# Reordering of the last image pairs' work on the Pool, PE, DVE and ACT engines of a ViT tower kernel, with the two norm2 output buffers exchanged and a Gelu table preload added

A Trainium2 kernel in raw Bass, reviewed for correctness before it was run.

## The reference

~~~python
import numpy as np
import jax
import jax.numpy as jnp
def _softmax(x, axis=-1):
    return jax.nn.softmax(x, axis=axis)
def _gelu(x):
    return jax.nn.gelu(x, approximate=True)
def _silu(x):
    return jax.nn.silu(x)
def _sigmoid(x):
    return jax.nn.sigmoid(x)
def _layernorm(x, axis=-1, eps=1e-05):
    m = jnp.mean(x, axis=axis, keepdims=True)
    v = jnp.var(x, axis=axis, keepdims=True)
    return (x - m) / jnp.sqrt(v + eps)
def _scatter_add(tgt, idx, src, axis=0):
    return tgt.at[idx].add(src)
def _segment_sum(src, seg, n):
    return jax.ops.segment_sum(src, seg, n)
kernel_name = 'mk_vit_tower_cls_d1_tok_img768_r4_34ed23'
def setup_inputs(seed: int=0):
    np.random.seed(seed)
    _w = jnp.asarray
    def _rec_inputs():
        import jax
        import jax.numpy as jnp
        _rk = jax.random.key(seed)
        x = -0.00016672 + 0.999947 * jax.random.normal(jax.random.fold_in(_rk, 1), (16, 128, 128, 3), jnp.float32)
        cls_tok = 0.02 * jax.random.normal(jax.random.fold_in(_rk, 5), (1, 1, 192), jnp.float32)
        return (x, cls_tok)
    x, cls_tok = _rec_inputs()
    def _L0_tok_setup():
        import jax, jax.numpy as jnp
        import numpy as np
        PATCH = 16
        D_MODEL = 192
        def _patchify(imgs, p):
            B, H, Wd, C = imgs.shape
            nh, nw = (H // p, Wd // p)
            x = imgs.reshape(B, nh, p, nw, p, C)
            x = x.transpose(0, 1, 3, 2, 4, 5)
            return x.reshape(B, nh * nw, p * p * C)
        key = jax.random.key(seed)
        k1, k2 = jax.random.split(key)
        B, H, W_, C = (64, 96, 96, 3)
        imgs = jax.random.normal(k1, (B, H, W_, C), dtype=jnp.float32)
        patch_dim = PATCH * PATCH * C
        W = jax.random.normal(k2, (patch_dim, D_MODEL), dtype=jnp.float32) * (1.0 / np.sqrt(patch_dim))
        b = jnp.zeros((D_MODEL,), dtype=jnp.float32)
        return {'imgs': imgs, 'W': W, 'b': b}
    _L0_tok_all = _L0_tok_setup()
    _L0_tok_in = {k: v for k, v in _L0_tok_all.items() if k in ('W', 'b')}
    del _L0_tok_all
    def _L0_attn_setup():
        import jax, jax.numpy as jnp
        import numpy as np
        D_IN = 192
        N_HEADS = 12
        HEAD_DIM = 192 // N_HEADS
        B, S = (4, 512)
        key = jax.random.key(seed)
        ks = jax.random.split(key, 10)
        sc = 0.02
        x = jax.random.normal(ks[0], (B, S, D_IN), dtype=jnp.float32)
        Wq = jax.random.normal(ks[1], (N_HEADS, D_IN, HEAD_DIM), dtype=jnp.float32) * sc
        Wk = jax.random.normal(ks[2], (N_HEADS, D_IN, HEAD_DIM), dtype=jnp.float32) * sc
        Wv = jax.random.normal(ks[3], (N_HEADS, D_IN, HEAD_DIM), dtype=jnp.float32) * sc
        bq = jax.random.normal(ks[4], (N_HEADS, HEAD_DIM), dtype=jnp.float32) * sc
        bk = jax.random.normal(ks[5], (N_HEADS, HEAD_DIM), dtype=jnp.float32) * sc
        bv = jax.random.normal(ks[6], (N_HEADS, HEAD_DIM), dtype=jnp.float32) * sc
        Wo = jax.random.normal(ks[7], (N_HEADS * HEAD_DIM, N_HEADS * HEAD_DIM), dtype=jnp.float32) * sc
        bo = jax.random.normal(ks[8], (N_HEADS * HEAD_DIM,), dtype=jnp.float32) * sc
        return {'x': x, 'Wq': Wq, 'Wk': Wk, 'Wv': Wv, 'bq': bq, 'bk': bk, 'bv': bv, 'Wo': Wo, 'bo': bo}
    _L0_attn_all = _L0_attn_setup()
    _L0_attn_in = {k: v for k, v in _L0_attn_all.items() if k in ('Wq', 'Wk', 'Wv', 'bq', 'bk', 'bv', 'Wo', 'bo')}
    del _L0_attn_all
    def _L0_ffn_setup():
        import jax, jax.numpy as jnp
        import numpy as np
        EPS = 1e-06
        def l2_normalize(x, axis):
            norm = jnp.sqrt(jnp.square(x).sum(axis=axis, keepdims=True))
            return x * (1.0 / (norm + EPS))
        key = jax.random.key(seed)
        ks = jax.random.split(key, 8)
        b, m, d = (32, 256, 192)
        n, p = (8, 4)
        h = d // 8
        X = jax.random.normal(ks[0], (b, m, d), dtype=jnp.float32)
        std_slot = float(np.sqrt(2.0 / (d + n * p)))
        slot_params = jax.random.normal(ks[1], (d, n, p), dtype=jnp.float32) * std_slot
        scale = jnp.ones((), dtype=jnp.float32)
        W_down = jax.random.normal(ks[2], (n, d, h), dtype=jnp.float32) * float(np.sqrt(1.0 / d))
        b_down = jnp.zeros((n, h), dtype=jnp.float32)
        W_up = jax.random.normal(ks[3], (n, h, d), dtype=jnp.float32) * float(np.sqrt(1.0 / h))
        b_up = jnp.zeros((n, d), dtype=jnp.float32)
        return {'X': X, 'slot_params': slot_params, 'scale': scale, 'W_down': W_down, 'b_down': b_down, 'W_up': W_up, 'b_up': b_up}
    _L0_ffn_all = _L0_ffn_setup()
    _L0_ffn_in = {k: v for k, v in _L0_ffn_all.items() if k in ('slot_params', 'scale', 'W_down', 'b_down', 'W_up', 'b_up')}
    del _L0_ffn_all
    return {'x': x, 'cls_tok': cls_tok, 'L0_tok_W': _L0_tok_in['W'], 'L0_tok_b': _L0_tok_in['b'], 'L0_attn_Wq': _L0_attn_in['Wq'], 'L0_attn_Wk': _L0_attn_in['Wk'], 'L0_attn_Wv': _L0_attn_in['Wv'], 'L0_attn_bq': _L0_attn_in['bq'], 'L0_attn_bk': _L0_attn_in['bk'], 'L0_attn_bv': _L0_attn_in['bv'], 'L0_attn_Wo': _L0_attn_in['Wo'], 'L0_attn_bo': _L0_attn_in['bo'], 'L0_ffn_slot_params': _L0_ffn_in['slot_params'], 'L0_ffn_scale': _L0_ffn_in['scale'], 'L0_ffn_W_down': _L0_ffn_in['W_down'], 'L0_ffn_b_down': _L0_ffn_in['b_down'], 'L0_ffn_W_up': _L0_ffn_in['W_up'], 'L0_ffn_b_up': _L0_ffn_in['b_up']}
def reference(x, cls_tok, L0_tok_W, L0_tok_b, L0_attn_Wq, L0_attn_Wk, L0_attn_Wv, L0_attn_bq, L0_attn_bk, L0_attn_bv, L0_attn_Wo, L0_attn_bo, L0_ffn_slot_params, L0_ffn_scale, L0_ffn_W_down, L0_ffn_b_down, L0_ffn_W_up, L0_ffn_b_up):
    import jax
    import jax.numpy as jnp
    def _L0_tok_ref(imgs, W, b):
        import jax, jax.numpy as jnp
        import numpy as np
        PATCH = 16
        D_MODEL = 192
        def _patchify(imgs, p):
            B, H, Wd, C = imgs.shape
            nh, nw = (H // p, Wd // p)
            x = imgs.reshape(B, nh, p, nw, p, C)
            x = x.transpose(0, 1, 3, 2, 4, 5)
            return x.reshape(B, nh * nw, p * p * C)
        x = _patchify(imgs, PATCH)
        return jnp.einsum('bnd,de->bne', x, W) + b
    def _L0_attn_ref(x, Wq, Wk, Wv, bq, bk, bv, Wo, bo):
        import jax, jax.numpy as jnp
        import numpy as np
        D_IN = 192
        N_HEADS = 12
        HEAD_DIM = 192 // N_HEADS
        B, S = (4, 512)
        b, n, _ = x.shape
        q = jnp.einsum('bnd,hdk->bhnk', x, Wq) + bq[None, :, None, :]
        k = jnp.einsum('bnd,hdk->bhnk', x, Wk) + bk[None, :, None, :]
        v = jnp.einsum('bnd,hdk->bhnk', x, Wv) + bv[None, :, None, :]
        scores = jnp.einsum('bhqk,bhsk->bhqs', q, k)
        causal = jnp.tril(jnp.ones((n, n), dtype=bool))
        scores = jnp.where(causal[None, None, :, :], scores, -jnp.inf)
        scale = 1.0 / jnp.sqrt(jnp.asarray(HEAD_DIM, dtype=scores.dtype))
        weights = jax.nn.softmax(scores * scale, axis=-1)
        ctx = jnp.einsum('bhqs,bhsk->bhqk', weights, v)
        ctx = ctx.transpose(0, 2, 1, 3).reshape(b, n, N_HEADS * HEAD_DIM)
        return ctx @ Wo + bo
    def _L0_ffn_ref(X, slot_params, scale, W_down, b_down, W_up, b_up):
        import jax, jax.numpy as jnp
        import numpy as np
        EPS = 1e-06
        def l2_normalize(x, axis):
            norm = jnp.sqrt(jnp.square(x).sum(axis=axis, keepdims=True))
            return x * (1.0 / (norm + EPS))
        b, m, d = X.shape
        _, n, p = slot_params.shape
        Xn = l2_normalize(X, axis=-1)
        sp = l2_normalize(slot_params, axis=1) * scale
        logits = jnp.einsum('bmd,dnp->bmnp', Xn, sp)
        D = jax.nn.softmax(logits, axis=1)
        C = jax.nn.softmax(logits.reshape(b, m, n * p), axis=2).reshape(b, m, n, p)
        X_tilde = jnp.einsum('bmd,bmnp->bnpd', Xn, D)
        H = jax.nn.gelu(jnp.einsum('bnpd,ndh->bnph', X_tilde, W_down) + b_down[None, :, None, :], approximate=False)
        Y_tilde = jnp.einsum('bnph,nhd->bnpd', H, W_up) + b_up[None, :, None, :]
        Y = jnp.einsum('bnpd,bmnp->bmd', Y_tilde, C)
        return Y
    h = _L0_tok_ref(x, L0_tok_W, L0_tok_b)
    h = jnp.concatenate([jnp.broadcast_to(cls_tok, (h.shape[0], 1, h.shape[2])), h], axis=1)
    h = h + _L0_attn_ref(_layernorm(h, axis=-1), L0_attn_Wq, L0_attn_Wk, L0_attn_Wv, L0_attn_bq, L0_attn_bk, L0_attn_bv, L0_attn_Wo, L0_attn_bo)
    h = h + _L0_ffn_ref(_layernorm(h, axis=-1), L0_ffn_slot_params, L0_ffn_scale, L0_ffn_W_down, L0_ffn_b_down, L0_ffn_W_up, L0_ffn_b_up)
    return h
_drawn_inputs = setup_inputs
def setup_inputs(seed=0):
    import zlib
    import numpy as np
    out = dict(_drawn_inputs(seed))
    spreads = {'L0_tok_b': (0.0, 0.1), 'L0_ffn_b_down': (0.0, 0.419), 'L0_ffn_b_up': (0.0, 0.1)}
    factors = {'cls_tok': 4.011,
     'L0_attn_Wq': 8.0,
     'L0_attn_Wk': 8.0,
     'L0_attn_bq': 62.227,
     'L0_attn_bk': 64.0,
     'L0_attn_bv': 8.0,
     'L0_attn_bo': 2.668,
     'L0_ffn_slot_params': 8.0,
     'L0_ffn_W_down': 8.0,
     'L0_ffn_W_up': 2.984}
    for name, (base, spread) in spreads.items():
        noise = np.random.default_rng([zlib.crc32(name.encode()), seed]).standard_normal(out[name].shape)
        drawn = base * np.exp(spread * noise) if base else spread * noise
        out[name] = jnp.asarray(drawn.astype(out[name].dtype))
    for name, factor in factors.items():
        out[name] = (out[name] * factor).astype(out[name].dtype)
    return out
~~~

## The kernel before

This version passed the check below.

Parts that the change does not touch are left out, as marked.

~~~python
from contextlib import ExitStack
import concourse.bass as bass
from concourse import mybir
F32 = mybir.dt.float32
BF16 = mybir.dt.bfloat16
ALU = mybir.AluOpType
ACT = mybir.ActivationFunctionType
AX = mybir.AxisListType
B, NPATCH, D, PIX = 16, 64, 192, 768
HEADS, HD = 12, 16
TOK = NPATCH + 1
EXPERTS, SLOTS, HID = 8, 4, 24
NS = EXPERTS * SLOTS
PAIRS = B // 2
KC = 2
DC = D // KC
PC = PIX // 128
HC = HEADS // KC
HP = HEADS // 2
HPC = HP // KC
VW = 2 * HD + 2
QW = 32
NG = EXPERTS // 4
GROUPS = B // 4
EARLY_IMAGES = B - 4
ACT_HEADS = 3
SM_SCALE = HD ** -0.5
LN_EPS = 1e-5
L2_EPS = 1e-6
MASKED = -1e30
FIELDS_A = [("cls", D), ("btok", D), ("bq", KC), ("bk", KC), ("scale", 1)]
FIELDS_B = [("wq", KC * D), ("wk", KC * D), ("wv", KC * D)]
FIELDS_D = [("bo", D), ("bv", D)]
FIELDS_C = [("wo", KC * D), ("slots", KC * NS), ("wdown", KC * EXPERTS * QW), ("wup", NG * D), ("bdown", NG), ("bup", D)]
# ... lines 35 to 42 left out
def vit_tower_kernel(nc, xt, wtok, pack_a, pack_b, pack_d, pack_c, out_tok, out_cls):
    with ExitStack() as ctx:
        def sb(name, shape, dt=F32):
            return ctx.enter_context(nc.sbuf_tensor(name, shape, dt))
        def sem(name):
            return ctx.enter_context(nc.semaphore(name))
# ... lines 49 to 104 left out
        ln2_s = sb("ln2_s", [128, 7])
        xn = sb("xn", [128, D])
        xn_last = sb("xn_last", [128, D])
        xn_t = sb("xn_t", [DC, KC, 129])
        c_max = sb("c_max", [128, 1])
# ... lines 110 to 127 left out
        c_rstd = sb("c_rstd", [64, 2])
        cls_ln = sb("cls_ln", [64, D])
        cls_ln_t = sb("cls_ln_t", [DC, KC, 64])
        cls_v = sb("cls_v", [64, D])
        cls_v_heads = sb("cls_v_heads", [HEADS, HP, VW])
        cls_v_t = sb("cls_v_t", [DC, KC, 64])
        cls_h = sb("cls_h", [64, D])
        c2_bn = sb("c2_bn", [64, 6])
        c2_mv = sb("c2_mv", [64, 2])
        c2_s = sb("c2_s", [64, 7])
        cls_xn = sb("cls_xn", [64, D])
        cls_xn_t = sb("cls_xn_t", [DC, KC, 64])
        cc_max = sb("cc_max", [64, 1])
        cc_exp = sb("cc_exp", [64, NS])
        cc_sum = sb("cc_sum", [64, 1])
        cc_inv = sb("cc_inv", [64, 1])
        cc = sb("cc", [64, 4, NS])
        cls_comb_t = sb("cls_comb_t", [128, GROUPS, B])
        cls_out = sb("cls_out", [B, D])
        idle = sb("idle", [128, 2 * 128], BF16)
        table = sb("table", [128, 3])
        bank = [ctx.enter_context(nc.psum_tensor(f"bank{i}", [128, 512], F32)) for i in (4, 5, 6, 7)]
        s_ps = ctx.enter_context(nc.psum_tensor("s_ps", [128, KC, 512], F32))
        pt_ps = ctx.enter_context(nc.psum_tensor("pt_ps", [128, 2, 512], F32))
        qx_ps, kl_ps, vm_ps, o_ps = bank
        cls_ps = pt_ps[:, 0, :]
        cls_end_ps = s_ps[:, 1, :]
        tok_first_ps, tok_second_ps = vm_ps, s_ps[:, 0, :]
        hid_ps = s_ps[:, 0, :]
        ys_bank = [s_ps[:, 1, :], pt_ps[:, 0, :], pt_ps[:, 1, :], vm_ps]
        y_bank = [o_ps, pt_ps[:, 0, :], pt_ps[:, 1, :]]
        yc_ps = s_ps[:, 1, :]
        last_context_ps, last_norm2_ps = pt_ps[:, 0, :], pt_ps[:, 1, :]
        in_next, in_a, in_b, in_c, in_d = (sem(n) for n in ("in_next", "in_a", "in_b", "in_c", "in_d"))
        in_first, in_wt = [sem("in_first_0"), sem("in_first_1")], [sem("in_wt_0"), sem("in_wt_1")]
        const_a, hidden_zero, slot_step, cls_step = (sem(n) for n in ("const_a", "hidden_zero", "slot_step", "cls_step"))
        idle_ready, cls_values, cls_bo, cls_xn_col, slot_inv_ready = (sem(n) for n in (
            "idle_ready", "cls_values", "cls_bo", "cls_xn_col", "slot_inv_ready"))
        (tok_done, ln1t_done, qk_done, v_done, s_done, pta_done, ptb_done, pv_done, ot_done, wo_done, xnt_done,
         ll_done, dc_done, xx_done) = (sem(n) for n in (
             "tok_done", "ln1t_done", "qk_done", "v_done", "s_done", "pta_done", "ptb_done", "pv_done", "ot_done",
             "wo_done", "xnt_done", "ll_done", "dc_done", "xx_done"))
        (h_ready, hbo_ready, ln1_step, ln1t_ready, q_ready, k_ready, km_act_ready, km_dve_ready, v_ready, smax_ready, ssub_ready,
         probs_ready, pta_ready, ptb_ready, pinv_ready, ctx_ready, ctxt_ready, h1_ready, ln2_step, xnt_ready,
         cmax_ready, cexp_ready, cinv_ready, comb_ready, dmax_ready, dexp_ready, dinv_ready, disp_ready,
         dcls_ready, dispt_ready, combt_ready, slots_ready) = (sem(n) for n in (
             "h_ready", "hbo_ready", "ln1_step", "ln1t_ready", "q_ready", "k_ready", "km_act_ready", "km_dve_ready",
             "v_ready",
             "smax_ready", "ssub_ready", "probs_ready", "pta_ready", "ptb_ready", "pinv_ready", "ctx_ready",
             "ctxt_ready", "h1_ready", "ln2_step", "xnt_ready", "cmax_ready", "cexp_ready", "cinv_ready",
             "comb_ready", "dmax_ready", "dexp_ready", "dinv_ready", "disp_ready", "dcls_ready", "dispt_ready",
             "combt_ready", "slots_ready"))
        passed = sem("passed")
        hid_done, hid_ready, ys_done, ys_ready, y_done, y_ready, yc_done, yc_ready, out_sp, out_act = (sem(n) for n in (
            "hid_done", "hid_ready", "ys_done", "ys_ready", "y_done", "y_ready", "yc_done", "yc_ready",
            "out_sp", "out_act"))
        SLOT_STEPS = 10
        WAIT_INPUTS, WAIT_NORM1, WAIT_COPY, WAIT_NORM2, WAIT_ROUTING = (
            15, 8, 6, 13, 20)
        IDENT, POWERS, HEAD_MASK, CAUSAL, CLS_HEADS, SLOT_MASK, CONSTANTS = 2, 5, 8, 12, 15, 18, 23
        LN1_STEPS, LN2_STEPS = 5, 7
        names = ("stats mean var_eps rstd ln ln_turned ln_t v_ps v v_heads v_turned v_t wo_ps h".split()
                 + [f"norm2_{i}" for i in range(1, LN2_STEPS)]
                 + "xn xn_turned xn_t logits max exp inv comb comb_turned comb_t".split())
        CLS = {name: i + 1 for i, name in enumerate(names)}
        def has(eng, s, n):
            if not isinstance(n, int) or n > 0:
                eng.wait_ge(s, n)
        def settled(eng):
            eng.sem_inc(passed, 1)
        def capped(n):
            return min(n, PAIRS) if isinstance(n, int) else n
        def all_slots(eng, run):
            run(1)
            with eng.Fori(2, PAIRS - 2) as t:
                run(t)
        EARLY_CHUNKS = 4
        PC_PARTS = [slice(0, PC // 2), slice(PC // 2, PC)]
        block = ctx.enter_context(nc.Block())
# ... lines 207 to 223 left out
        def _(pool):
# ... lines 225 to 261 left out
            def residual(p):
                pool.wait_ge(h_ready, p + 1)
                pool.tensor_tensor(h_all[:, p, :], h_tok[:, :], b_o, ALU.add).then_inc(hbo_ready, 1)
            def norm2_powers(p):
                power(ln2_s[:, 2:4], ln2_s[:, 0:2], powers[:, 1:3], ln2_step, LN2_STEPS * p + 3)
            def cls_share(p):
                pool.wait_ge(disp_ready, p + 1)
                has(pool, xx_done, p)
                settled(pool)
                pool.tensor_scalar(disp_cls[:, :], ident[0:64, 0:64], disp[:, 128:129], None,
                                   ALU.mult).then_inc(dcls_ready, 1)
            def slot(t):
                norm2_powers(t - 1)
                norm1_power(t + 2)
                residual(t + 2)
                cls_share(t - 1)
            norm1_power(0)
            power(c_rstd[:, 1:2], c_rstd[:, 0:1], powers[0:64, 0:1], cls_step, CLS["var_eps"])
            pool.wait_ge(in_d, 16)
            residual(0)
            norm1_power(1)
            residual(1)
            late_masks()
            power(slot_ss[:, :, :], slot_ss[:, :, :], halves[:, :, :], slot_step, 6)
            power(c2_s[:, 2:4], c2_s[:, 0:2], powers[0:64, 1:3], cls_step, CLS["norm2_3"])
            norm1_power(2)
            residual(2)
            all_slots(pool, slot)
            norm2_powers(PAIRS - 3)
            cls_share(PAIRS - 3)
            norm2_powers(PAIRS - 2)
            norm2_powers(PAIRS - 1)
            cls_share(PAIRS - 2)
            cls_share(PAIRS - 1)
        @block.tensor
        def _(pe):
            mm, tr = pe.matmul, pe.transpose
            def two_transposes(dst, src, rows):
                for kc in range(KC):
                    last = tr(dst[0:DC, kc * rows:(kc + 1) * rows], src[0:rows, kc * DC:(kc + 1) * DC],
                              ident[0:rows, 0:rows])
                return last
            def two_chunks(dst, lhs, rhs, first=True):
                for kc in range(KC):
                    last = mm(dst, lhs(kc), rhs(kc), start=first and kc == 0, stop=kc == KC - 1)
                return last
            def keep_clock(n, bank):
                for _ in range(n):
                    mm(bank[:, 0:2 * 128], idle[:, 0:128], idle[:, :], start=True, stop=True)
            def cls_part(result):
                if result == "ln_turned":
# ... lines 313 to 326 left out
                if result == "xn_turned":
                    pe.wait_ge(cls_step, CLS["xn"])
                    pe.wait_ge(q_ready, 2)
                    two_transposes(qx_ps, cls_xn, 64).then_inc(cls_step, 1)
                if result == "logits":
                    two_chunks(cls_end_ps[0:64, 0:NS], lambda k: cls_xn_t[:, k, :], lambda k: slot_dirs[:, k, 0, :])\
                        .then_inc(cls_step, 1)
# ... lines 334 to 337 left out
            def queries_and_keys(p, early):
# ... lines 339 to 342 left out
                for m in range(KC):
                    q_rhs = lambda k: ln1_t[:, k, :, 1:TOK]
                    k_rhs = lambda k: ln1_t[:, k, :, :]
                    two_chunks(qx_ps[0:DC, m * 128:(m + 1) * 128], lambda k: w_q[:, k, m * DC:(m + 1) * DC], q_rhs)
                    last = two_chunks(kl_ps[0:DC, m * 2 * TOK:(m + 1) * 2 * TOK],
                                      lambda k: w_k[:, k, m * DC:(m + 1) * DC], k_rhs)
                last.then_inc(qk_done, 1)
            def embedding(p, bank, first=False, chunks=range(PC)):
                if chunks.start == 0:
                    if not first:
                        pe.wait_ge(in_next, 16 * p)
                    has(pe, slots_ready, p - 3)
                    has(pe, v_ready, p - 1)
                x = xt_first if first else xt_next
                for c in chunks:
# ... lines 358 to 394 left out
            def context(p, early):
                pe.wait_ge(ptb_ready, p + 1)
                if early:
                    has(pe, h1_ready, p)
                    pe.wait_ge(v_ready, p + 1)
                if early and p == 0:
                    pe.wait_ge(cls_values, 1)
# ... lines 402 to 416 left out
            def projection(p, early):
# ... lines 418 to 420 left out
                two_chunks(o_ps[:, 0:D], lambda k: ctx_t[:, k, :], lambda k: w_o[:, k, :]).then_inc(wo_done, 1)
            def turn_norm2(p, tokens, bank):
                pe.wait_ge(ln2_step, LN2_STEPS * (p + 1))
                has(pe, q_ready, capped(p + 3))
                two_transposes(bank, tokens, 128).then_inc(xnt_done, 1)
            def logits(p, early):
                pe.wait_ge(xnt_ready, p + 1)
                if early:
# ... lines 429 to 435 left out
                two_chunks(kl_ps[0:64, 64:64 + 129],
                           lambda k: slot_dirs[:, k, :, :].rearrange("p b s -> p (b s)"),
                           lambda k: xn_t[:, k, :], first=False).then_inc(ll_done, 1)
            def turn_weights(p):
                pe.wait_ge(disp_ready, p + 1)
                settled(pe)
                tr(qx_ps[:, 128:256], comb[:, :, :, :].rearrange("p c b s -> p (c b s)"), ident[:, :])
                tr(qx_ps[:, 0:64], disp[:, 0:128], ident[0:64, 0:64]).then_inc(dc_done, 1)
            def slot_inputs(p, tokens):
                pe.wait_ge(dispt_ready, p + 1)
                pe.wait_ge(dcls_ready, p + 1)
                has(pe, v_ready, capped(p + 3))
                for kc in range(KC):
                    mm(vm_ps[0:DC, kc * 64:(kc + 1) * 64], tokens[:, kc * DC:(kc + 1) * DC], disp_t[:, :],
                       start=True, stop=False)
                    last = mm(vm_ps[0:DC, kc * 64:(kc + 1) * 64], cls_xn[:, kc * DC:(kc + 1) * DC],
                              disp_cls[:, :], start=False, stop=True)
                last.then_inc(xx_done, 1)
            def slot(t):
                early = isinstance(t, int)
# ... lines 456 to 458 left out
                embedding(t + 2, vm_ps)
                turn_norm2(t - 1, xn, qx_ps)
                turn_probs(t)
                logits(t - 1, early)
                context(t, early)
                values(t + 1)
                scores(t + 1, 0, early)
                turn_weights(t - 1)
                turn_context(t, kl_ps)
                turn_norm1(t + 2)
                scores(t + 1, 1, early)
                slot_inputs(t - 1, xn)
                projection(t, early)
            def hidden_units(images):
                for n in range(EXPERTS):
                    g, j = divmod(n, 4)
# ... lines 475 to 501 left out
            pe.wait_ge(idle_ready, 1)
            keep_clock(WAIT_INPUTS, vm_ps)
            embedding(0, tok_first_ps, True)
            embedding(1, tok_second_ps)
            keep_clock(WAIT_NORM1, qx_ps)
            pe.wait_ge(const_a, IDENT)
            turn_norm1(0)
            cls_part("ln_turned")
            keep_clock(WAIT_COPY, qx_ps)
            pe.wait_ge(cls_step, CLS["ln_t"])
            pe.wait_ge(in_b, 16)
# ... lines 513 to 523 left out
            embedding(2, vm_ps, chunks=range(0, EARLY_CHUNKS))
            pe.wait_ge(cls_bo, 1)
            turn_probs(0)
            embedding(2, vm_ps, chunks=range(EARLY_CHUNKS, PC))
            context(0, True)
            values(1)
            scores(1, 0, True)
            turn_context(0, kl_ps)
            cls_part("xn_turned")
            turn_norm1(2)
            scores(1, 1, True)
            projection(0, True)
            all_slots(pe, slot)
            queries_and_keys(PAIRS - 1, True)
            turn_probs(PAIRS - 2)
            pe.wait_ge(slots_ready, PAIRS - 3)
            pe.wait_ge(v_ready, PAIRS - 1)
            keep_clock(WAIT_COPY, vm_ps)
            turn_norm2(PAIRS - 3, xn, qx_ps)
            context(PAIRS - 2, True)
            logits(PAIRS - 3, True)
            values(PAIRS - 1)
            scores(PAIRS - 1, 0, True)
            scores(PAIRS - 1, 1, True)
            turn_context(PAIRS - 2, last_context_ps)
            turn_weights(PAIRS - 3)
            projection(PAIRS - 2, True)
            slot_inputs(PAIRS - 3, xn)
            pe.wait_ge(ssub_ready, KC * PAIRS)
            cls_part("logits")
            turn_probs(PAIRS - 1)
            pe.wait_ge(v_ready, PAIRS)
            pe.wait_ge(slots_ready, EARLY_IMAGES // 2)
            hidden_units(range(0, EARLY_IMAGES))
            context(PAIRS - 1, True)
            turn_norm2(PAIRS - 2, xn, qx_ps)
            turn_context(PAIRS - 1, last_context_ps)
            logits(PAIRS - 2, True)
            cls_part("comb_turned")
            projection(PAIRS - 1, True)
            keep_clock(WAIT_ROUTING, vm_ps)
            turn_weights(PAIRS - 2)
            turn_norm2(PAIRS - 1, xn_last, last_norm2_ps)
            pe.wait_ge(cls_step, CLS["comb_t"])
            pe.wait_ge(hid_ready, EXPERTS)
            slot_outputs(0)
            logits(PAIRS - 1, True)
            slot_inputs(PAIRS - 2, xn)
            slot_outputs(1)
            slot_outputs(2)
            turn_weights(PAIRS - 1)
            token_outputs(0)
            token_outputs(1)
            pe.wait_ge(slots_ready, PAIRS - 1)
            slot_inputs(PAIRS - 1, xn_last)
            token_outputs(2)
            cls_outputs(0)
            pe.wait_ge(slots_ready, PAIRS)
            hidden_units(range(EARLY_IMAGES, B))
            for p in range(3, EARLY_IMAGES // 2):
                token_outputs(p)
            cls_outputs(1)
            slot_outputs(GROUPS - 1)
            cls_outputs(2)
            token_outputs(PAIRS - 2)
            token_outputs(PAIRS - 1)
            cls_outputs(GROUPS - 1)
        @block.vector
        def _(dve):
            dve.memset(table[:, :], 0.0)
            dve.memset(idle[:, :], 0.0).then_inc(idle_ready, 1)
            dve.memset(v_pairs[:, :, :, :], 0.0).then_inc(slot_step, 1)
            dve.memset(comb[:, :, :, :], 0.0).then_inc(slot_step, 1)
            dve.memset(hidden[:, :, :, :, :], 0.0).then_inc(hidden_zero, 1)
            dve.wait_ge(slot_step, 2)
# ... lines 599 to 648 left out
            def cls_largest_logit():
                dve.wait_ge(cls_step, CLS["logits"])
                dve.tensor_reduce(cc_max[:, :], cls_end_ps[0:64, 0:NS], AX.X, ALU.max, negate=True)\
                   .then_inc(cls_step, 1)
# ... lines 653 to 669 left out
            def slot_directions():
# ... lines 671 to 683 left out
                            slot_inv[:, k, :].unsqueeze(1).to_broadcast([DC, EXPERTS, SLOTS]), ALU.mult)
                last.then_inc(slot_step, 1)
            def largest_scores(p):
                src = s_ps[:, :, 0:HC * TOK].rearrange("p m (h j) -> p m h j", j=TOK)
                for m in range(KC):
                    dve.wait_ge(s_done, KC * p + m + 1)
                    dve.tensor_reduce(s_max[:, m * HC:(m + 1) * HC], src[:, m], AX.X, ALU.max).then_inc(smax_ready, 1)
                for m in range(KC):
                    dve.wait_ge(smax_ready, KC * p + m + 1)
                    has(dve, probs_ready, KC * (p - 1) + m + 1)
                    dve.tensor_tensor(
                        s_sub[:, m * HC:(m + 1) * HC, :], src[:, m],
                        s_max[:, m * HC:(m + 1) * HC].unsqueeze(2).to_broadcast([128, HC, TOK]), ALU.subtract)\
                       .then_inc(ssub_ready, 1)
            def residual_and_variance(p):
                dve.wait_ge(wo_done, p + 1)
                dve.wait_ge(hbo_ready, p + 1)
                dve.tensor_tensor(h_all[:, p, :], o_ps[:, 0:D], h_all[:, p, :], ALU.add).then_inc(h1_ready, 1)
                dve.wait_ge(h1_ready, p + 1)
                norm2_variance(ln2_bn, ln2_mv, ln2_s, h_all[:, p, :], ln2_step, LN2_STEPS * p)
            def norm2(p, tokens):
                if tokens is xn:
                    has(dve, xx_done, p)
                norm2_scaled(ln2_mv, ln2_s, h_all[:, p, :], tokens[:, :], ln2_step, LN2_STEPS * p)
            def spread_keys(p, early):
                dve.wait_ge(k_ready, p + 1)
                has(dve, s_done, KC * p)
                if early and p == 0:
                    dve.wait_ge(const_a, HEAD_MASK)
                for h in range(ACT_HEADS, HC):
                    last = dve.tensor_scalar(k_heads[:, :, :, h, :],
                                             k_t[:, :, :].rearrange("d m (b j) -> d m b j", j=TOK),
                                             head_mask[:, h:h + 1], None, ALU.mult)
                last.then_inc(km_dve_ready, 1)
            def norm1_statistics(p, bank):
                dve.wait_ge(tok_done, p + 1)
                has(dve, hbo_ready, p)
                has(dve, ln1_step, LN1_STEPS * p)
                dve.tensor_tensor(h_tok[:, :], bank[:, 0:D], b_tok, ALU.add).then_inc(h_ready, 1)
                dve.wait_ge(h_ready, p + 1)
                dve.bn_stats(ln1_bn[:, :], h_tok[:, :]).then_inc(ln1_step, 1)
                dve.wait_ge(ln1_step, LN1_STEPS * p + 1)
                settled(dve)
# ... lines 727 to 753 left out
            def routing_weights(p):
# ... lines 755 to 762 left out
                    rows = slice(64 * b, 64 * b + 64)
                    last = dve.tensor_scalar(comb[rows, :, b, :], c_exp[rows].unsqueeze(1).to_broadcast([64, 2, NS]),
                                             c_inv[rows, 0:1], None, ALU.mult)
                last.then_inc(comb_ready, 1)
                dve.wait_ge(dinv_ready, p + 1)
                dve.tensor_scalar(disp[:, :], d_exp[:, :], d_inv[:, 0:1], None, ALU.mult).then_inc(disp_ready, 1)
            def spread_values(p):
                dve.wait_ge(v_done, p + 1)
                has(dve, pv_done, p)
                for b in range(2):
                    rows = slice(64 * b, 64 * b + 64)
                    for e in range(2):
                        head = lambda x: x[rows].rearrange("p (i e d) -> p e i d", e=2, d=HD)[:, e]
                        last = dve.tensor_tensor(v_pairs[64 * e:64 * e + 64, b, :, HD * e:HD * e + HD],
                                                 head(vm_ps[:, 0:D]), head(b_v), ALU.add)
                last.then_inc(v_ready, 1)
            def slot(t):
                early = isinstance(t, int)
                largest_scores(t)
                residual_and_variance(t - 1)
                norm2(t - 1, xn)
                if early and t == 1:
                    slot_directions()
                spread_keys(t + 1, early)
                norm1_statistics(t + 2, vm_ps)
                largest_logits(t - 1)
                norm1(t + 2)
                routing_weights(t - 1)
                normalise_context(t)
                spread_values(t + 1)
            def slot_biases(c):
                dve.wait_ge(ys_done, c + 1)
                dve.tensor_tensor(y_slots[:, c, :], ys_bank[c][:, 0:D], b_up, ALU.add).then_inc(ys_ready, 1)
            def token_residual(p):
                dve.wait_ge(y_done, p + 1)
                dve.tensor_tensor(h_all[:, p, :], y_bank[p % 3][:, 0:D], h_all[:, p, :], ALU.add).then_inc(y_ready, 1)
            dve.wait_ge(in_a, 16)
            norm1_statistics(0, tok_first_ps)
            cls_statistics()
            norm1(0)
            cls_norm()
            norm1_statistics(1, tok_second_ps)
            norm1(1)
            cls_value()
            spread_keys(0, True)
            spread_values(0)
            slot_squares()
            largest_scores(0)
            cls_output()
            spread_keys(1, True)
            norm1_statistics(2, vm_ps)
            normalise_context(0)
            cls_norm2()
            norm1(2)
            spread_values(1)
            all_slots(dve, slot)
            largest_scores(PAIRS - 2)
            residual_and_variance(PAIRS - 3)
            norm2(PAIRS - 3, xn)
            spread_keys(PAIRS - 1, False)
            normalise_context(PAIRS - 2)
            largest_logits(PAIRS - 3)
            spread_values(PAIRS - 1)
            routing_weights(PAIRS - 3)
            largest_scores(PAIRS - 1)
            residual_and_variance(PAIRS - 2)
            norm2(PAIRS - 2, xn)
            cls_largest_logit()
            normalise_context(PAIRS - 1)
            cls_weights()
            largest_logits(PAIRS - 2)
            residual_and_variance(PAIRS - 1)
            routing_weights(PAIRS - 2)
            cls_rows()
            norm2(PAIRS - 1, xn_last)
            slot_biases(0)
            largest_logits(PAIRS - 1)
            routing_weights(PAIRS - 1)
            slot_biases(1)
            slot_biases(2)
            dve.wait_ge(dc_done, PAIRS)
            dve.wait_ge(xx_done, PAIRS - 1)
            dve.tensor_copy(disp_t[:, :], qx_ps[:, 0:64]).then_inc(dispt_ready, 1)
            for p in range(EARLY_IMAGES // 2):
                token_residual(p)
            slot_biases(GROUPS - 1)
            for p in range(EARLY_IMAGES // 2, PAIRS):
                token_residual(p)
            dve.wait_ge(yc_done, 1)
            dve.tensor_tensor(cls_out[:, :], yc_ps[0:B, 0:D], cls_h[0:B, :], ALU.add).then_inc(yc_ready, 1)
        @block.scalar
        def _(act):
            for i, part in enumerate(PC_PARTS):
                act.dma_start(xt_first[:, part, :], xt[0, :, part, :]).then_inc(in_first[i], 16)
            act.dma_start(xt_next[:, :, :], xt[1]).then_inc(in_next, 16)
            act.dma_start(pd[:, :], pack_d).then_inc(in_d, 16)
            def load_table(function, into):
                act.wait_ge(idle_ready, 1)
                act.activation(table[:, into:into + 1], table[:, 0:1], function)
            def halves_of(ps, n):
                return ps[0:DC, 0:2 * n].rearrange("p (k r) -> p k r", k=KC)
            def exponentials(p):
                has(act, ptb_done, p)
                for m in range(KC):
                    heads = slice(m * HC, (m + 1) * HC)
                    act.wait_ge(ssub_ready, KC * p + m + 1)
                    last = act.activation(probs[:, heads, :], s_sub[:, heads, 1:TOK], ACT.Exp, scale=SM_SCALE)
                    if m == KC - 1:
                        last = act.activation(probs_cls[:, :], s_sub[:, :, 0], ACT.Exp, scale=SM_SCALE)
                    last.then_inc(probs_ready, 1)
            def queries(p):
                act.wait_ge(qk_done, p + 1)
                has(act, s_done, KC * p)
                for m in range(KC):
                    last = act.activation(q_t[:, m, :], qx_ps[0:DC, m * 128:(m + 1) * 128], ACT.Identity,
                                          bias=b_q[0:DC, m:m + 1])
                last.then_inc(q_ready, 1)
# ... lines 880 to 885 left out
            def spread_keys(p, early):
# ... lines 887 to 893 left out
                last.then_inc(km_act_ready, 1)
            def turned_norm2(p, bank):
                act.wait_ge(xnt_done, p + 1)
                has(act, ll_done, p)
                act.activation(xn_t[:, :, 0:128], halves_of(bank, 128), ACT.Copy).then_inc(xnt_ready, 1)
            def turned_probs(p):
                act.wait_ge(pta_done, p + 1)
                has(act, pv_done, p)
# ... lines 902 to 906 left out
            def routing(p):
                act.wait_ge(cmax_ready, p + 1)
                act.wait_ge(dmax_ready, p + 1)
                has(act, comb_ready, p)
                act.activation(c_exp[:, :], kl_ps[:, 0:NS], ACT.Exp, bias=c_max[:, 0:1],
                               accum_out=c_sum[:, 0:1]).then_inc(cexp_ready, 1)
                has(act, disp_ready, p)
                act.activation(d_exp[:, :], kl_ps[0:64, 64:64 + 129], ACT.Exp, bias=d_max[:, 0:1],
                               accum_out=d_sum[:, 0:1]).then_inc(dexp_ready, 1)
            def turned_weights(p):
                act.wait_ge(dc_done, p + 1)
                has(act, xx_done, p)
                if isinstance(p, int) and p == PAIRS - 1:
                    act.wait_ge(dispt_ready, PAIRS)
                else:
                    act.activation(disp_t[:, :], qx_ps[:, 0:64], ACT.Copy).then_inc(dispt_ready, 1)
                act.activation(comb_t[:, p, :], qx_ps[:, 128:256], ACT.Copy).then_inc(combt_ready, 1)
            def turned_context(p, bank):
                act.wait_ge(ot_done, p + 1)
                has(act, wo_done, p)
                act.activation(ctx_t[:, :, :], halves_of(bank, 128), ACT.Copy).then_inc(ctxt_ready, 1)
            def turned_norm1(p):
# ... lines 929 to 934 left out
                last.then_inc(ln1t_ready, 1)
            def slot_inputs(p):
                act.wait_ge(xx_done, p + 1)
                act.activation(slots_t[:, :, bass.ds(2 * p, 2), :].rearrange("d k b s -> d k (b s)"),
                               halves_of(vm_ps, 64), ACT.Copy).then_inc(slots_ready, 1)
            def slot(t):
                exponentials(t)
                queries(t + 1)
                keys(t + 1)
                spread_keys(t + 1, False)
                turned_norm2(t - 1, qx_ps)
                turned_probs(t)
                routing(t - 1)
                turned_weights(t - 1)
                turned_context(t, kl_ps)
                turned_norm1(t + 2)
                slot_inputs(t - 1)
            def hidden_units(images):
                for n in range(EXPERTS):
                    g, j = divmod(n, 4)
                    rows = slice(32 * j, 32 * j + 32)
                    at = g * 64 + images.start * SLOTS
                    act.activation(hidden[rows, g, images.start:images.stop, n, :],
                                   hid_ps[rows, at:at + len(images) * SLOTS].rearrange("p (b s) -> p b s", s=SLOTS),
                                   ACT.Gelu, bias=b_down[rows, g:g + 1]).then_inc(hid_ready, 1)
            turned_norm1(0)
            act.wait_ge(cls_step, CLS["ln_turned"])
            act.activation(ln1_t[:, :, :, 0], halves_of(cls_ps, 64)[:, :, 0:2], ACT.Copy)
            act.activation(cls_ln_t[:, :, :], halves_of(cls_ps, 64), ACT.Copy).then_inc(cls_step, 1)
            queries(0)
            keys(0)
            turned_norm1(1)
            spread_keys(0, True)
            act.wait_ge(cls_step, CLS["v_turned"])
            act.activation(cls_v_t[:, :, :], halves_of(cls_ps, 64), ACT.Copy).then_inc(cls_step, 1)
            queries(1)
            keys(1)
            exponentials(0)
            turned_probs(0)
            spread_keys(1, True)
            turned_context(0, kl_ps)
            act.wait_ge(cls_step, CLS["xn_turned"])
            act.activation(cls_xn_t[:, :, :], halves_of(qx_ps, 64), ACT.Copy).then_inc(cls_step, 1)
            act.activation(xn_t[:, :, 128:129], halves_of(qx_ps, 64)[:, :, 0:1], ACT.Copy).then_inc(cls_xn_col, 1)
            turned_norm1(2)
            all_slots(act, slot)
            exponentials(PAIRS - 2)
            turned_probs(PAIRS - 2)
            queries(PAIRS - 1)
            keys(PAIRS - 1)
            turned_norm2(PAIRS - 3, qx_ps)
            spread_keys(PAIRS - 1, False)
            routing(PAIRS - 3)
            turned_context(PAIRS - 2, last_context_ps)
            turned_weights(PAIRS - 3)
            slot_inputs(PAIRS - 3)
            exponentials(PAIRS - 1)
            turned_probs(PAIRS - 1)
            turned_norm2(PAIRS - 2, qx_ps)
            act.wait_ge(cls_step, CLS["max"])
            act.activation(cc_exp[:, :], cls_end_ps[0:64, 0:NS], ACT.Exp, bias=cc_max[:, 0:1],
                           accum_out=cc_sum[:, 0:1]).then_inc(cls_step, 1)
            turned_context(PAIRS - 1, last_context_ps)
            routing(PAIRS - 2)
            act.wait_ge(hid_done, 1)
            act.wait_ge(hidden_zero, 1)
            hidden_units(range(0, EARLY_IMAGES))
            turned_norm2(PAIRS - 1, last_norm2_ps)
            turned_weights(PAIRS - 2)
            load_table(ACT.Exp, 1)
            routing(PAIRS - 1)
            slot_inputs(PAIRS - 2)
            load_table(ACT.Gelu, 2)
            turned_weights(PAIRS - 1)
            slot_inputs(PAIRS - 1)
            act.wait_ge(hid_done, 2)
            hidden_units(range(EARLY_IMAGES, B))
            act.wait_ge(y_ready, PAIRS - 1)
            act.dma_start(out_tok[:, PAIRS - 2, :], h_all[:, PAIRS - 2, :]).then_inc(out_act, 16)
            act.wait_ge(out_act, 16)
def _packed(np, fields, arrays, rows):
    got = np.zeros((rows, width(fields)), np.float32)
    at = 0
    for name, n in fields:
        a = arrays[name]
        got[:a.shape[0], at:at + n] = a.reshape(a.shape[0], n)
        at += n
    return got
def kernel(**inputs):
    import numpy as np
    import concourse.bacc as bacc
    from concourse.bass_utils import run_bass_kernel_spmd
    a = {k.removeprefix("L0_"): np.asarray(v) for k, v in inputs.items()}
# ... lines 1028 to 1056 left out
    for name, v in (("xt", x), ("wtok", wt), ("pack_a", pack_a), ("pack_b", pack_b), ("pack_d", pack_d), ("pack_c", pack_c)):
        arrays[name] = np.ascontiguousarray(v)
        args.append(nc.dram_tensor(name, arrays[name].shape, F32, kind="ExternalInput").ap())
    args.append(nc.dram_tensor("out_tok", (128, PAIRS, D), F32, kind="ExternalOutput").ap())
    args.append(nc.dram_tensor("out_cls", (B, D), F32, kind="ExternalOutput").ap())
# ... lines 1062 to 1068 left out
~~~

## The change

The change shortens the tail after the pair loop by bringing attention for the last two pairs forward and filling the waits with routing work of pair PAIRS-3. Pair PAIRS-2 now normalises into `xn_last` and pair PAIRS-1 into `xn`, so norm2 of PAIRS-2 no longer waits for `slot_inputs(PAIRS-3)` to release `xn`. The early `hidden_units` move behind `projection(PAIRS-1)`. The Gelu table is loaded ahead of them, and an unused wait constant is dropped.

~~~diff
--- before.py
+++ after.py
@@ -144,9 +144,9 @@
         cc = sb("cc", [64, 4, NS])
         cls_comb_t = sb("cls_comb_t", [128, GROUPS, B])
         cls_out = sb("cls_out", [B, D])
         idle = sb("idle", [128, 2 * 128], BF16)
-        table = sb("table", [128, 3])
+        table = sb("table", [128, 4])
         bank = [ctx.enter_context(nc.psum_tensor(f"bank{i}", [128, 512], F32)) for i in (4, 5, 6, 7)]
         s_ps = ctx.enter_context(nc.psum_tensor("s_ps", [128, KC, 512], F32))
         pt_ps = ctx.enter_context(nc.psum_tensor("pt_ps", [128, 2, 512], F32))
         qx_ps, kl_ps, vm_ps, o_ps = bank
@@ -181,10 +181,10 @@
         hid_done, hid_ready, ys_done, ys_ready, y_done, y_ready, yc_done, yc_ready, out_sp, out_act = (sem(n) for n in (
             "hid_done", "hid_ready", "ys_done", "ys_ready", "y_done", "y_ready", "yc_done", "yc_ready",
             "out_sp", "out_act"))
         SLOT_STEPS = 10
-        WAIT_INPUTS, WAIT_NORM1, WAIT_COPY, WAIT_NORM2, WAIT_ROUTING = (
-            15, 8, 6, 13, 20)
+        WAIT_INPUTS, WAIT_NORM1, WAIT_COPY, WAIT_ROUTING = (
+            15, 8, 6, 20)
         IDENT, POWERS, HEAD_MASK, CAUSAL, CLS_HEADS, SLOT_MASK, CONSTANTS = 2, 5, 8, 12, 15, 18, 23
         LN1_STEPS, LN2_STEPS = 5, 7
         names = ("stats mean var_eps rstd ln ln_turned ln_t v_ps v v_heads v_turned v_t wo_ps h".split()
                  + [f"norm2_{i}" for i in range(1, LN2_STEPS)]
@@ -287,10 +287,10 @@
             norm1_power(2)
             residual(2)
             all_slots(pool, slot)
             norm2_powers(PAIRS - 3)
+            norm2_powers(PAIRS - 2)
             cls_share(PAIRS - 3)
-            norm2_powers(PAIRS - 2)
             norm2_powers(PAIRS - 1)
             cls_share(PAIRS - 2)
             cls_share(PAIRS - 1)
         @block.tensor
@@ -540,43 +540,42 @@
             pe.wait_ge(v_ready, PAIRS - 1)
             keep_clock(WAIT_COPY, vm_ps)
             turn_norm2(PAIRS - 3, xn, qx_ps)
             context(PAIRS - 2, True)
-            logits(PAIRS - 3, True)
             values(PAIRS - 1)
             scores(PAIRS - 1, 0, True)
             scores(PAIRS - 1, 1, True)
             turn_context(PAIRS - 2, last_context_ps)
-            turn_weights(PAIRS - 3)
+            logits(PAIRS - 3, True)
             projection(PAIRS - 2, True)
-            slot_inputs(PAIRS - 3, xn)
             pe.wait_ge(ssub_ready, KC * PAIRS)
             cls_part("logits")
             turn_probs(PAIRS - 1)
-            pe.wait_ge(v_ready, PAIRS)
-            pe.wait_ge(slots_ready, EARLY_IMAGES // 2)
-            hidden_units(range(0, EARLY_IMAGES))
+            turn_weights(PAIRS - 3)
             context(PAIRS - 1, True)
-            turn_norm2(PAIRS - 2, xn, qx_ps)
+            turn_norm2(PAIRS - 2, xn_last, qx_ps)
+            slot_inputs(PAIRS - 3, xn)
             turn_context(PAIRS - 1, last_context_ps)
             logits(PAIRS - 2, True)
             cls_part("comb_turned")
             projection(PAIRS - 1, True)
+            pe.wait_ge(slots_ready, EARLY_IMAGES // 2)
+            hidden_units(range(0, EARLY_IMAGES))
             keep_clock(WAIT_ROUTING, vm_ps)
             turn_weights(PAIRS - 2)
-            turn_norm2(PAIRS - 1, xn_last, last_norm2_ps)
+            turn_norm2(PAIRS - 1, xn, last_norm2_ps)
             pe.wait_ge(cls_step, CLS["comb_t"])
             pe.wait_ge(hid_ready, EXPERTS)
             slot_outputs(0)
             logits(PAIRS - 1, True)
-            slot_inputs(PAIRS - 2, xn)
+            slot_inputs(PAIRS - 2, xn_last)
             slot_outputs(1)
             slot_outputs(2)
             turn_weights(PAIRS - 1)
             token_outputs(0)
             token_outputs(1)
             pe.wait_ge(slots_ready, PAIRS - 1)
-            slot_inputs(PAIRS - 1, xn_last)
+            slot_inputs(PAIRS - 1, xn)
             token_outputs(2)
             cls_outputs(0)
             pe.wait_ge(slots_ready, PAIRS)
             hidden_units(range(EARLY_IMAGES, B))
@@ -700,11 +699,10 @@
                 dve.wait_ge(hbo_ready, p + 1)
                 dve.tensor_tensor(h_all[:, p, :], o_ps[:, 0:D], h_all[:, p, :], ALU.add).then_inc(h1_ready, 1)
                 dve.wait_ge(h1_ready, p + 1)
                 norm2_variance(ln2_bn, ln2_mv, ln2_s, h_all[:, p, :], ln2_step, LN2_STEPS * p)
-            def norm2(p, tokens):
-                if tokens is xn:
-                    has(dve, xx_done, p)
+            def norm2(p, tokens, used):
+                has(dve, xx_done, used)
                 norm2_scaled(ln2_mv, ln2_s, h_all[:, p, :], tokens[:, :], ln2_step, LN2_STEPS * p)
             def spread_keys(p, early):
                 dve.wait_ge(k_ready, p + 1)
                 has(dve, s_done, KC * p)
@@ -779,9 +777,9 @@
             def slot(t):
                 early = isinstance(t, int)
                 largest_scores(t)
                 residual_and_variance(t - 1)
-                norm2(t - 1, xn)
+                norm2(t - 1, xn, t - 1)
                 if early and t == 1:
                     slot_directions()
                 spread_keys(t + 1, early)
                 norm1_statistics(t + 2, vm_ps)
@@ -817,25 +815,25 @@
             spread_values(1)
             all_slots(dve, slot)
             largest_scores(PAIRS - 2)
             residual_and_variance(PAIRS - 3)
-            norm2(PAIRS - 3, xn)
+            norm2(PAIRS - 3, xn, PAIRS - 3)
             spread_keys(PAIRS - 1, False)
             normalise_context(PAIRS - 2)
+            spread_values(PAIRS - 1)
+            largest_scores(PAIRS - 1)
             largest_logits(PAIRS - 3)
-            spread_values(PAIRS - 1)
+            residual_and_variance(PAIRS - 2)
             routing_weights(PAIRS - 3)
-            largest_scores(PAIRS - 1)
-            residual_and_variance(PAIRS - 2)
-            norm2(PAIRS - 2, xn)
+            norm2(PAIRS - 2, xn_last, 0)
             cls_largest_logit()
             normalise_context(PAIRS - 1)
             cls_weights()
             largest_logits(PAIRS - 2)
             residual_and_variance(PAIRS - 1)
             routing_weights(PAIRS - 2)
             cls_rows()
-            norm2(PAIRS - 1, xn_last)
+            norm2(PAIRS - 1, xn, PAIRS - 2)
             slot_biases(0)
             largest_logits(PAIRS - 1)
             routing_weights(PAIRS - 1)
             slot_biases(1)
@@ -978,34 +976,35 @@
             act.activation(xn_t[:, :, 128:129], halves_of(qx_ps, 64)[:, :, 0:1], ACT.Copy).then_inc(cls_xn_col, 1)
             turned_norm1(2)
             all_slots(act, slot)
             exponentials(PAIRS - 2)
+            queries(PAIRS - 1)
             turned_probs(PAIRS - 2)
-            queries(PAIRS - 1)
             keys(PAIRS - 1)
             turned_norm2(PAIRS - 3, qx_ps)
             spread_keys(PAIRS - 1, False)
+            turned_context(PAIRS - 2, last_context_ps)
+            exponentials(PAIRS - 1)
             routing(PAIRS - 3)
-            turned_context(PAIRS - 2, last_context_ps)
+            turned_probs(PAIRS - 1)
             turned_weights(PAIRS - 3)
+            turned_norm2(PAIRS - 2, qx_ps)
             slot_inputs(PAIRS - 3)
-            exponentials(PAIRS - 1)
-            turned_probs(PAIRS - 1)
-            turned_norm2(PAIRS - 2, qx_ps)
             act.wait_ge(cls_step, CLS["max"])
             act.activation(cc_exp[:, :], cls_end_ps[0:64, 0:NS], ACT.Exp, bias=cc_max[:, 0:1],
                            accum_out=cc_sum[:, 0:1]).then_inc(cls_step, 1)
             turned_context(PAIRS - 1, last_context_ps)
             routing(PAIRS - 2)
+            load_table(ACT.Gelu, 1)
             act.wait_ge(hid_done, 1)
             act.wait_ge(hidden_zero, 1)
             hidden_units(range(0, EARLY_IMAGES))
             turned_norm2(PAIRS - 1, last_norm2_ps)
             turned_weights(PAIRS - 2)
-            load_table(ACT.Exp, 1)
+            load_table(ACT.Exp, 2)
             routing(PAIRS - 1)
             slot_inputs(PAIRS - 2)
-            load_table(ACT.Gelu, 2)
+            load_table(ACT.Gelu, 3)
             turned_weights(PAIRS - 1)
             slot_inputs(PAIRS - 1)
             act.wait_ge(hid_done, 2)
             hidden_units(range(EARLY_IMAGES, B))
~~~

## The check

The check is the build for the chip, then a run in the instruction-level simulator with its race detector on. The run must end, and the outputs must be finite and agree with the reference within bounds. The ways it can end:

A. it passes
B. a data race: two accesses to the same memory (SBUF, PSUM or DRAM) that nothing orders, a PSUM bank conflict among them
C. a semaphore race: a wait that different increments can meet, or an increment or clear that is not ordered with a wait and can change what the wait sees
D. deadlock or hang: instructions wait on each other for ever, whether the build finds the cycle, the simulator stops, or the run times out
E. NaN or inf turns up in an output or on the way
F. wrong values: finite, but they differ from the reference by more than the check allows
G. a read of memory that was never written or still holds another tile's data, or an access out of bounds
H. the build refuses the kernel: no space, an operand or instruction that the hardware rules do not allow, or a check of the builder such as low-precision accumulation
I. the chip stops the program with an error

## The review, before the run

The risk is in PSUM banks whose release used to be implied by waits that have now moved. PAIRS is 8, the loop covers t = 1..5, and the tail handles pairs 5, 6 and 7.

**`qx_ps`, the place that deserves the least trust.** The new PE order is `turn_weights(5)`, `context(7)`, `turn_norm2(6, xn_last, qx_ps)`, `slot_inputs(5, xn)`.
- `turn_weights(5)` writes `qx_ps[:, 128:256]` and `qx_ps[:, 0:64]`. ACT reads both in `turned_weights(5)`: `disp_t` from 0:64 (`dispt_ready`) and `comb_t` from 128:256 (`combt_ready`).
- `turn_norm2(6)` then transposes into `qx_ps[0:96, 0:192]` and beyond (2 × 128 columns), over both regions.

The waits on PE between the two writes are these:
- `context(7)` waits `ptb_ready` 8, `h1_ready` 7 and `v_ready` 8.
- `turn_norm2(6)` waits `ln2_step` 49 and `q_ready` 8.

None of them follows ACT's `turned_weights(5)`:
- ACT now runs `turned_probs(7)` before `turned_weights(5)`, so `ptb_ready` 8 comes too early to prove the read.
- `q_ready` 8 comes from `queries(7)`, earlier still.
- `ln2_step` 49 comes from DVE and Pool. DVE reaches `norm2(6, xn_last, 0)` straight after `routing_weights(5)`, which itself releases `turn_weights(5)`, and `used` = 0 means no wait on `xx_done`.
- `h1_ready` 7 needs only `projection(6)`, and `v_ready` 8 only `values(7)`.

The old order had `slot_inputs(5)` (waits `dispt_ready` 6) and `pe.wait_ge(slots_ready, EARLY_IMAGES // 2)` before this transpose. ACT increments `slots_ready` to 6 after both copies, so the bank was free. Both waits now come after the transpose. Inside the loop, `queries_and_keys` sits between `turn_weights` and the next `turn_norm2`; the tail has no such step here.

Timing may often favour the copies, since `context(7)` takes a while, but nothing orders them. The Trainium skill's PSUM page says a TensorE write and a ScalarE read in one bank and quadrant need a semaphore. The hidden lines of `context` could hold a wait on `combt_ready`, but that helper has no use for this bank.

**`xn` and `xn_last`: safe.** `xn_last` has no earlier reader when `norm2(6)` writes it. `norm2(7, xn, 6)` waits for `xx_done` 6, after `slot_inputs(5, xn)`. The loop's `norm2(t - 1, xn, t - 1)` keeps its old count.

**`kl_ps`: safe.** `logits(5)` now follows `scores(7, ...)`, which need the keys already read. `logits(6)` follows `turn_weights(5)`, whose `disp_ready` 6 implies that `routing(5)` has finished. `logits(7)` is covered likewise by `disp_ready` 7.

**`pt_ps`: safe.** `projection(6)` follows ACT's copy of the context before `turn_probs(7)` reuses the bank. `context(7)` waits `ptb_ready` 8 before `turn_context(7)`.

**`vm_ps`, `s_ps`, `o_ps`: safe.** `slot_inputs(5)` waits `v_ready` 8. `keep_clock(WAIT_ROUTING, vm_ps)` follows `slots_ready` 6. `hidden_units` and the cls logits follow `ssub_ready` 16. `context(7)` waits `h1_ready` 7.

**Deadlock: none found.**
- Pool's `norm2_powers(6)` before `cls_share(5)` needs `residual_and_variance(6)`. DVE now runs that before `routing_weights(5)`, and it needs only `projection(6)`, which precedes `slot_inputs(5)` on PE.
- ACT's `turned_norm2(6)` before `slot_inputs(5)` matches PE's order.
- ACT's `queries(7)` before `turned_probs(6)` needs only `queries_and_keys(7)`, issued first on PE.
- `cc_exp` precedes `comb_turned`, with its inputs ready.

**Counts and shapes: safe.** Every helper still runs once per pair. `table` has four columns for indices 0 to 3. `WAIT_NORM2` has no visible use. The arithmetic is unchanged.

Chances: A 0.12, B 0.79, C 0.01, D 0.02, E 0.01, F 0.02, G 0.01, H 0.02, I 0.00.

Forecast: B

## The result

The version failed with a data race.

~~~text
PsumBankConflict: PSUM bank conflict (core 0): PE WRITE(bank4) and the earlier Activation READ(bank4) both use PSUM bank 0, partitions 0-31, and nothing orders them: the earlier instruction is Activation instruction #171 and engine PE is only synchronized with Activation instructions through #169. Two engines may not access one 2048-byte PSUM bank within the same 32-partition quadrant at the same time, reads included and whether or not their bytes overlap (here partitions 0-127 on Activation and 0-95 on PE): the bank is one single-ported RAM per partition and the hardware does not arbitrate. On trn2 the NEFF runs to completion and NRT reports TRAINIUM_NC_ERROR_TYPE_PSUM_COLLISION (NRT_EXEC_COMPLETED_WITH_ERR, code 1004), a colliding read can return corrupted data and a colliding Activation or DVE write is mostly dropped; measured for every pairing of a PE write, an Activation read or write and a DVE read or write in one block, clean across quadrants and across banks. Order the two with a semaphore wait, or put them on different banks. (neuron-cc's scheduler fences such pairs, in a pass concourse does not run; Tile serializes the accesses to each PSUM bank.)
Prior Instruction I-1614 : ACT Activation out=[dt.float32@comb_t_set+640:[[1024, 128], [1, 128]]] in=[dt.float32@bank4_set+128:[[512, 128], [1, 128]], 0, 1, 0] func=ActivationFunctionType.Copy  update:S[combt_ready]++1
Current Instruction I-704 :  PE Matmult wait:S[q_ready]>=8 out=[dt.float32@bank4_set:[[512, 96], [1, 128]]] in=[dt.float32@ident_set:[[128, 128], [1, 128]], dt.float32@xn_last_set:[[192, 128], [1, 96]]] start_tensor_calc=True stop_tensor_calc=True is_transpose=True tile_size=(128, 128) tile_position=(0, 0) 
~~~

## The repair

A later version passed the same check. Against the failing version:

~~~diff
--- before.py
+++ after.py
@@ -546,19 +546,19 @@
             scores(PAIRS - 1, 1, True)
             turn_context(PAIRS - 2, last_context_ps)
             logits(PAIRS - 3, True)
             projection(PAIRS - 2, True)
             pe.wait_ge(ssub_ready, KC * PAIRS)
             cls_part("logits")
             turn_probs(PAIRS - 1)
             turn_weights(PAIRS - 3)
             context(PAIRS - 1, True)
-            turn_norm2(PAIRS - 2, xn_last, qx_ps)
+            turn_norm2(PAIRS - 2, xn_last, last_norm2_ps)
             slot_inputs(PAIRS - 3, xn)
             turn_context(PAIRS - 1, last_context_ps)
             logits(PAIRS - 2, True)
             cls_part("comb_turned")
             projection(PAIRS - 1, True)
             pe.wait_ge(slots_ready, EARLY_IMAGES // 2)
             hidden_units(range(0, EARLY_IMAGES))
             keep_clock(WAIT_ROUTING, vm_ps)
             turn_weights(PAIRS - 2)
@@ -981,19 +981,19 @@
             turned_probs(PAIRS - 2)
             keys(PAIRS - 1)
             turned_norm2(PAIRS - 3, qx_ps)
             spread_keys(PAIRS - 1, False)
             turned_context(PAIRS - 2, last_context_ps)
             exponentials(PAIRS - 1)
             routing(PAIRS - 3)
             turned_probs(PAIRS - 1)
             turned_weights(PAIRS - 3)
-            turned_norm2(PAIRS - 2, qx_ps)
+            turned_norm2(PAIRS - 2, last_norm2_ps)
             slot_inputs(PAIRS - 3)
             act.wait_ge(cls_step, CLS["max"])
             act.activation(cc_exp[:, :], cls_end_ps[0:64, 0:NS], ACT.Exp, bias=cc_max[:, 0:1],
                            accum_out=cc_sum[:, 0:1]).then_inc(cls_step, 1)
             turned_context(PAIRS - 1, last_context_ps)
             routing(PAIRS - 2)
             load_table(ACT.Gelu, 1)
             act.wait_ge(hid_done, 1)
             act.wait_ge(hidden_zero, 1)
~~~

## Which parts matter

Each of these was run through the same check:

- only the part of the repair at lines 555 to 555 (from `turn_norm2(PAIRS - 2, xn_last, qx_ps)`) of the failing version: passed the check
- only the part of the repair at lines 990 to 990 (from `turned_norm2(PAIRS - 2, qx_ps)`) of the failing version: failed with a data race, as before

## Why

The bank at fault is `qx_ps`, the tool's bank4. With PAIRS = 8, three details identify the two accesses.

- The Activation instruction reads `bank4_set+128` into `comb_t_set+640`. Each pair has 128 columns of `comb_t`, so 640 = 5 · 128 is pair 5. It is the second copy in `turned_weights(PAIRS - 3)`: `act.activation(comb_t[:, p, :], qx_ps[:, 128:256], ACT.Copy)`.
- The PE instruction transposes `xn_last` with `q_ready>=8`. In this version only `turn_norm2(PAIRS - 2, xn_last, qx_ps)` transposes `xn_last`, and `capped(p + 3)` is 8 for p = 6.
- Its output is 96 partitions by columns 0:128, the first of the two transposes.

The bytes of this pair do not overlap. They share a bank and its partitions 0-95, which is enough.

In code order, PE runs `turn_weights(PAIRS - 3)`, which writes columns 0:64 and 128:256 of `qx_ps`, then `context(PAIRS - 1, True)`, then the transpose. None of the waits PE has passed by then shows that ACT's copies are done:

- `ptb_ready` 8 is raised by `turned_probs(PAIRS - 1)`, which the change moved in front of `turned_weights(PAIRS - 3)`.
- `q_ready` 8 is raised earlier still.
- `ln2_step` 49 comes from DVE and Pool. Their work for pair 6 does not depend on the copies.

This agrees with the message that PE is synchronized "only" through #169. #171 is the `comb_t` copy. By the order of ACT's code, #170 would be the `disp_t` copy and #169 the end of `turned_probs(PAIRS - 1)`; that numbering is inferred.

Before the change the ordering was there at least twice. ACT ran `turned_weights(PAIRS - 3)` ahead of `turned_probs(PAIRS - 1)`, so `ptb_ready` 8 covered the copies. PE also passed `pe.wait_ge(slots_ready, EARLY_IMAGES // 2)` before the transpose. The change swapped the ACT calls and moved the PE wait behind the transpose, which removed both.

The repair sends pair 6's transpose to `last_norm2_ps`, that is `pt_ps[:, 1, :]`. The earlier probabilities there have been read once `context(PAIRS - 1, True)` passes its `ptb_ready` wait. `logits(PAIRS - 2, True)` waits for `xnt_ready` 7 before `turn_norm2(PAIRS - 1, xn, last_norm2_ps)` reuses the bank. The next PE write to `qx_ps` visible in the tail, `turn_weights(PAIRS - 2)`, stands behind `slots_ready` 6.

The runs of parts say which line removes the message. The PE line alone, 555, passed. The ACT line alone, 990, left the race.

Line 555 alone is still not a correct kernel by reading. ACT would then copy `halves_of(qx_ps, 128)` into `xn_t`. Columns 0:64 and 128:256 of that bank hold pair 5's transposed weights, and the rest is older data. Line 990 restores the data flow, and both lines together are the cure.

Why the check accepts line 555 alone is not settled. A possible reason is that the right logits come from L2-normalised tokens and the softmax weights copied in their place are small too, so that the routing softmaxes stay near uniform either way. Only one pair would be affected. This was not run separately.

The exchange of `xn` and `xn_last`, the Gelu preload, the wider `table` and the removed `WAIT_NORM2` stay as they were in the version that passes. Another repair would keep `qx_ps` and put a PE wait on `combt_ready` for six copies before the transpose (not run).

## On a chip

Yes, if the two overlap in time: the Trainium skill's page "PSUM — Partial Sum Buffer" says a TensorE write and a ScalarE read in one bank and quadrant raise `PSUM_COLLISION` (status 1004) and the read can return wrong data. By the code, a transpose that ran ahead of the copies would also overwrite the weights ACT has yet to copy. Nothing shown tells how often the timing would make them meet.

## The review in hindsight

The review forecast B and named the bank, both instructions and the missing edge. The deciding step was to list every PE wait between the two writes of `qx_ps` and ask what each proves about ACT: "ACT now runs `turned_probs(7)` before `turned_weights(5)`, so `ptb_ready` 8 comes too early to prove the read." It also found where the old order had been held, in `pe.wait_ge(slots_ready, EARLY_IMAGES // 2)`, and saw that this wait had moved behind the transpose.

One detail is loose. It gives the transpose's output as "`qx_ps[0:96, 0:192]` and beyond (2 × 128 columns)"; with `rows` = 128 the two transposes cover columns 0:256. This does not weaken the argument, since the conflict is by bank, and the reported pair does not overlap in bytes.

It listed `pt_ps` as safe, which fits the passing repair that moved the transpose there. It left a little doubt over the omitted lines of `context`, and the tool's "through #169" shows that they hold no helpful wait.

## What to carry to other kernels

When calls are reordered on several engines, list each PSUM bank's successive users again. For every write, find a wait that can be met only after the previous reader's read, directly or through another engine; a semaphore from the reader's engine proves nothing about work now placed behind its increment. Disjoint columns do not help, because the conflict is per bank and 32-partition quadrant. When a producer moves to another bank, move its reader too: here the producer's line alone passed the check, so a passing run does not prove that the reader follows.
